# A change to a kernel

A Trainium2 kernel in raw Bass. Each change is traced through the code before it is run; then its result is given, and at the end why.

## The inputs

The reference program's inputs, by name, type and shape:

~~~text
L0_attn_hidden_states: float32 [2, 1024, 256]
L0_attn_W_attn: float32 [256, 768]
L0_attn_b_attn: float32 [768]
L0_attn_W_proj: float32 [256, 256]
L0_attn_b_proj: float32 [256]
L0_ffn_router_w: float32 [8, 256]
L0_ffn_wg: float32 [8, 256, 176]
L0_ffn_wu: float32 [8, 256, 176]
L0_ffn_wd: float32 [8, 176, 256]
L0_ffn_sg: float32 [256, 352]
L0_ffn_su: float32 [256, 352]
L0_ffn_sd: float32 [352, 256]
L1_attn_x_r: float32 [1, 1, 256]
L1_attn_x_w: float32 [1, 1, 256]
L1_attn_x_k: float32 [1, 1, 256]
L1_attn_x_v: float32 [1, 1, 256]
L1_attn_x_a: float32 [1, 1, 256]
L1_attn_x_g: float32 [1, 1, 256]
L1_attn_w0: float32 [1, 1, 256]
L1_attn_w1: float32 [256, 64]
L1_attn_w2: float32 [64, 256]
L1_attn_a0: float32 [1, 1, 256]
L1_attn_a1: float32 [256, 64]
L1_attn_a2: float32 [64, 256]
L1_attn_v0: float32 [1, 1, 256]
L1_attn_v1: float32 [256, 32]
L1_attn_v2: float32 [32, 256]
L1_attn_g1: float32 [256, 128]
L1_attn_g2: float32 [128, 256]
L1_attn_k_k: float32 [1, 1, 256]
L1_attn_k_a: float32 [1, 1, 256]
L1_attn_r_k: float32 [4, 64]
L1_attn_W_r: float32 [256, 256]
L1_attn_W_k: float32 [256, 256]
L1_attn_W_v: float32 [256, 256]
L1_attn_W_o: float32 [256, 256]
L1_attn_gn_scale: float32 [4, 64]
L1_attn_gn_offset: float32 [4, 64]
L1_ffn_Wg: float32 [2, 256]
L1_ffn_W0a: float32 [512, 256]
L1_ffn_b0a: float32 [512]
L1_ffn_W0b: float32 [256, 512]
L1_ffn_b0b: float32 [256]
L1_ffn_W1a: float32 [512, 256]
L1_ffn_b1a: float32 [512]
L1_ffn_W1b: float32 [256, 512]
L1_ffn_b1b: float32 [256]
~~~

## The kernel

This version passes the check below. Parts that the changes do not touch are left out, as marked.

~~~python
from contextlib import ExitStack
import numpy as np
import concourse.bass as bass
from concourse import mybir
ALU = mybir.AluOpType
ACT = mybir.ActivationFunctionType
AX = mybir.AxisListType
F32 = mybir.dt.float32
BF16 = mybir.dt.bfloat16
U32 = mybir.dt.uint32
ds = bass.ds
P = 128
B, S, E = 2, 1024, 256
TILES = B * S // P
TPB = S // P
EH = E // P
HEADS, HD = 32, 8
# ... lines 18 to 27 left out
        self.eng, self.sem, self.done, self.round = eng, sem, 0, None
    def loop(self, i, each):
        self.round, self.each, self.start = i, each, self.done
    def end(self, rounds):
        assert self.done - self.start == self.each, self.done - self.start
        self.round, self.done = None, self.start + self.each * rounds
    def mark(self, ins):
        ins.then_inc(self.sem, 1)
        self.done += 1
        return self.done
    def wait(self, mark=None):
        mark = self.done if mark is None else mark
        self.eng.wait_ge(self.sem, mark if self.round is None else self.round * self.each + mark)
    def link(self, ins):
        self.mark(ins)
        self.wait()
def layernorm_stats(nc, tag, x, mean, rstd, eps):
    with ExitStack() as ctx:
        sb = lambda n, s, d=F32: ctx.enter_context(nc.sbuf_tensor(tag + n, s, d))
        sem = lambda n: ctx.enter_context(nc.semaphore(tag + n))
        stats = sb("stats", [P, TILES, 6])
        half, diff, var, std = (sb(n, [P, TILES]) for n in ("half", "diff", "var", "std"))
        chain_s, var_ready, std_ready = sem("chain"), sem("var_ready"), sem("std_ready")
# ... lines 51 to 69 left out
            def _(act):
                act.wait_ge(var_ready, 1)
                act.activation(std[:, :], var[:, :], ACT.Sqrt, bias=eps[:, 0:1]).then_inc(std_ready, 1)
def qkv_phase(nc, x, mean, rstd, ident, w, bias, qparts, kparts, v):
    with ExitStack() as ctx:
        sb = lambda n, s, d=F32: ctx.enter_context(nc.sbuf_tensor("qkv_" + n, s, d))
        ps = lambda n, s, d=F32: ctx.enter_context(nc.psum_tensor("qkv_" + n, s, d))
        sem = lambda n: ctx.enter_context(nc.semaphore("qkv_" + n))
        xn = [sb(f"xn{b}", [P, E]) for b in range(B)]
        xt = [sb(f"xt{b}", [P, EH, P]) for b in range(B)]
# ... lines 80 to 95 left out
                def low(t, b):
                    dve.wait_ge(s["mid_ready"], t * B + b + 1)
                    for n, buf in enumerate((qparts, kparts)):
                        dve.tensor_tensor(parts_at(t, buf, 2, b),
                                          rest[b][:, n * E:(n + 1) * E].rearrange("p (g c) -> p g c", g=GPB),
                                          parts_at(t, buf, 1, b), ALU.subtract)
# ... lines 102 to 138 left out
            def _(pool):
                with pool.Fori(0, TPB) as t:
                    for b in range(B):
                        pool.wait_ge(s["rest_ready"], (t * B + b) * 2 + 2)
                        for n, buf in enumerate((qparts, kparts)):
                            last = pool.tensor_copy(parts_at(t, buf, 1, b),
                                                    rest[b][:, n * E:(n + 1) * E].rearrange("p (g c) -> p g c", g=GPB))
                        last.then_inc(s["mid_ready"], 1)
# ... lines 147 to 161 left out
ROWS = 64
PRODUCTS = 6
SHIFT_ROW = PRODUCTS * HD
# ... lines 165 to 167 left out
STEPS = [(c, kt) for c in range(NQC) for kt in KEY_ORDER[c]]
# ... lines 169 to 181 left out
        for _ in range(count):
# ... lines 183 to 187 left out
        step = []
# ... lines 189 to 207 left out
        after = [n for n, e in enumerate(step) if e[0] in ("scores", "turn", "pv", "out")
                 and not any(x == ("turn", 1) for x in step[n + 1:])]
# ... lines 210 to 219 left out
SHARED = ("turn", "shift", "out")
# ... lines 221 to 223 left out
    before = sum(e[0] in SHARED for e in events[:n])
    first, second, full = shared_uses("m"), shared_uses("sm"), shared_uses("psm")
# ... lines 226 to 232 left out
        sb = lambda n, s, d=F32: ctx.enter_context(nc.sbuf_tensor("at_" + n, s, d))
        ps = lambda n, s, d=F32: ctx.enter_context(nc.psum_tensor("at_" + n, s, d))
        sem = lambda n: ctx.enter_context(nc.semaphore("at_" + n))
# ... lines 236 to 263 left out
            def program(eng):
                slot(eng, -1, 1, "m")
                slot(eng, 0, 0, "sm")
                with eng.Fori(0, UNITS // 2 - 2) as r:
                    slot(eng, r * 2 + 1, 1, "psm")
                    slot(eng, r * 2 + 2, 0, "psm")
                slot(eng, UNITS - 3, 1, "psm")
                slot(eng, UNITS - 2, 0, "psm")
                slot(eng, UNITS - 1, 1, "ps")
                slot(eng, UNITS, 0, "p")
# ... lines 274 to 431 left out
                    def link(ins):
                        ins.then_inc(s["pool_chain"], 1)
                        base[0] = base[0] + 1
                        pool.wait_ge(s["pool_chain"], base[0])
# ... lines 436 to 455 left out
            def _(dve):
                dve.memset(block_max[:, :, :], NEG)
                for i in range(2):
                    dve.memset(vs[i][:, :, :, HD + 1:32], 0.0)
                    dve.memset(vs[i][:, :, :, HD:HD + 1], 1.0)
# ... lines 461 to 475 left out
            def _(pe):
                slots(tensor_slot)(pe)
            @block.scalar
            def _(act):
                slots(scalar_slot)(act)
            @block.vector
            def _(dve):
                slots(vector_slot)(dve)
            @block.gpsimd
            def _(pool):
                build_stack(pool, 0)
                slots(pool_slot)(pool)
            @block.sync
            def _(sp):
                slots(sync_slot)(sp)
def project_attention(nc, attn, x, bias, ident, w):
    with ExitStack() as ctx:
        sb = lambda n, s, d=F32: ctx.enter_context(nc.sbuf_tensor("pa_" + n, s, d))
        ps = lambda n, s, d=F32: ctx.enter_context(nc.psum_tensor("pa_" + n, s, d))
        sem = lambda n: ctx.enter_context(nc.semaphore("pa_" + n))
# ... lines 496 to 505 left out
            def _(pool):
                pool.sem_inc(turn_psum, B)
                pool.sem_inc(proj_used, B)
                with pool.Fori(0, TPB) as t:
                    for b in range(B):
                        pool.wait_ge(turn_psum, t * B + b + 1)
                        pool.tensor_copy(tile[b][:, :].rearrange("p (g c) -> p g c", g=GPB),
                                         attn[:, b * GPB:(b + 1) * GPB, ds(t, 1), :].rearrange("p g t c -> p (g t) c")
                                         ).then_inc(tile_ready, 1)
                        pool.tensor_tensor(x_tile(t, b), x_tile(t, b), bias[:, :], ALU.add).then_inc(biased, 1)
# ... lines 516 to 531 left out
            def _(act):
                with act.Fori(0, TPB) as t:
                    for b in range(B):
                        act.wait_ge(turn_psum, t * B + b + 1 + B)
                        act.copy(turned[b][:, :, :], p_turn[b][:, 0:E].rearrange("p (h c) -> p h c", h=EH)
                                 ).then_inc(turn_ready, 1)
            @block.vector
            def _(dve):
                with dve.Fori(0, TPB) as t:
                    for b in range(B):
                        dve.wait_ge(proj_ready, t * B + b + 1)
                        dve.wait_ge(biased, t * B + b + 1)
                        dve.tensor_tensor(x_tile(t, b), p_proj[b][:, 0:E], x_tile(t, b), ALU.add
                                          ).then_inc(proj_used, 1)
def normalise_and_turn(nc, tag, x, mean, rstd, ident, xt):
    with ExitStack() as ctx:
        sb = lambda n, s, d=F32: ctx.enter_context(nc.sbuf_tensor(tag + n, s, d))
        ps = lambda n, s, d=F32: ctx.enter_context(nc.psum_tensor(tag + n, s, d))
        sem = lambda n: ctx.enter_context(nc.semaphore(tag + n))
# ... lines 551 to 553 left out
        with nc.Block() as block:
            @block.vector
            def _(dve):
                dve.sem_inc(turned, 2)
                dve.sem_inc(taken, 2)
                with dve.Fori(0, TILES // 4) as r:
                    for i in range(4):
                        if i % 2 == 0:
                            dve.wait_ge(turned, r * 2 + i // 2 + 1)
                        dve.tensor_scalar(xn[i][:, :], x[:, ds(r * 4 + i, 1), :].rearrange("p a e -> p (a e)"),
                                          mean[:, ds(r * 4 + i, 1)], rstd[:, ds(r * 4 + i, 1)],
                                          ALU.subtract, ALU.mult).then_inc(xn_ready, 1)
# ... lines 566 to 577 left out
            def _(act):
                with act.Fori(0, TILES // 4) as r:
                    for j in range(2):
                        act.wait_ge(turned, r * 2 + j + 3)
                        act.copy(xt[:, :, ds(r, 1), 1 + 2 * j * P:1 + 2 * (j + 1) * P].rearrange("p h r c -> p (h r) c"),
                                 p_turn[j][:, :].rearrange("p (h c) -> p h c", h=EH)).then_inc(taken, 1)
# ... lines 584 to 586 left out
TB = 512
NB = B * S // TB
SLICES = EXPERTS + 1
def router_phase(nc, xt, wr, ident, ident16, priority, gates_t):
    with ExitStack() as ctx:
        sb = lambda n, s, d=F32: ctx.enter_context(nc.sbuf_tensor("ro_" + n, s, d))
        ps = lambda n, s, d=F32: ctx.enter_context(nc.psum_tensor("ro_" + n, s, d))
        sem = lambda n: ctx.enter_context(nc.semaphore("ro_" + n))
# ... lines 595 to 597 left out
        row = {n: sb(n, [P, TILES]) for n in "top sum first top2 first2 total inv".split()}
# ... lines 599 to 602 left out
        chain_s, logits_ready, logits_in, tok_ready, shifted_ready, exp_ready, parts_ready, gates_ready = (
            sem(n) for n in "chain logits_ready logits_in tok_ready shifted_ready exp_ready parts_ready gates_ready".split())
        def rows(name):
            return row[name][:, :].unsqueeze(2).to_broadcast(T3)
        with nc.Block() as block:
# ... lines 608 to 625 left out
            def _(act):
                act.wait_ge(logits_ready, 1)
                act.copy(logits_t[:, :, :], p_logits[0:EXPERTS, :, :]).then_inc(logits_in, 1)
                act.wait_ge(shifted_ready, 1)
                act.activation(work["gate"][:, :, :], work["shifted"][:, :, :], ACT.Exp).then_inc(exp_ready, 1)
                act.wait_ge(gates_ready, 1)
                act.copy(gates_t[:, :], p_gates[:, :].bitcast(BF16)[0:3 * SLICES, :])
            @block.vector
            def _(dve):
# ... lines 635 to 648 left out
                dve.tensor_tensor(w["shifted"], tok, rows("top"), ALU.subtract).then_inc(shifted_ready, 1)
                dve.wait_ge(exp_ready, 1)
# ... lines 651 to 665 left out
                dve.tensor_tensor(parts[:, :, 2, 0:EXPERTS], w["rest"], parts[:, :, 1, 0:EXPERTS],
                                  ALU.subtract).then_inc(parts_ready, 1)
def moe_phase(nc, x, xt, gates_t, select, w_gate, w_up, w_down):
    with ExitStack() as ctx:
        sb = lambda n, s, d=F32: ctx.enter_context(nc.sbuf_tensor("moe_" + n, s, d))
        ps = lambda n, s, d=F32: ctx.enter_context(nc.psum_tensor("moe_" + n, s, d))
        sem = lambda n: ctx.enter_context(nc.semaphore("moe_" + n))
# ... lines 673 to 677 left out
        gate_ready, up_ready, sel_ready, act_ready, prod_ready, hidden_ready, down_ready, down_used = (
            sem(n) for n in "gate_ready up_ready sel_ready act_ready prod_ready hidden_ready down_ready down_used".split())
        def rows(m):
            return min(P, WIDTH - m * P)
        with nc.Block() as block:
            @block.tensor
            def _(pe):
                with pe.Fori(0, NB) as n:
                    def down(m):
# ... lines 687 to 711 left out
            def _(act):
                with act.Fori(0, NB) as n:
                    for m in range(MT):
                        k, i = rows(m), m % 2
                        act.wait_ge(gate_ready, n * MT + m + 1)
                        if m >= 2:
                            act.wait_ge(prod_ready, n * MT + m - 1)
                        act.activation(act_out[i][0:k, :], p_gate[i][0:k, :], ACT.Silu).then_inc(act_ready, 1)
            @block.vector
            def _(dve):
                dve.sem_inc(down_used, 1)
                with dve.Fori(0, NB) as n:
# ... lines 724 to 734 left out
                                          ALU.mult).then_inc(hidden_ready, 1)
                    dve.wait_ge(down_ready, n * MT + MT)
                    tiles = x[:, ds(n * 4, 4), :]
                    dve.tensor_tensor(tiles, p_down[:, :, :], tiles, ALU.add).then_inc(down_used, 1)
RH, RN = 4, 64
L = 64
KAPPA = float(np.exp(-0.5))
CPB = TB // L
# ... lines 743 to 914 stand in the diff
    return {n: i + 1 for i, n in enumerate(names)} | {"each": len(names)}
INNER = [m for m in LEVELS if m > 1]
PE_MARKS = marks_of("turn", "a1", "a2", "a3", "w0", *[f"{k}{m}" for m in INNER for k in ("z", "xz", "zy")
                                                      if not (k == "xz" and m == INNER[-1])],
                    "ta", "r", "yv", "gh0", "gh1", "ys0", "hop0", "ys1", "hop1")
DVE_MARKS = marks_of("a1e", "a1o", "a2e", "a2o", "x1e", "x1o", "x1", "y1m", "y1",
                     *[f"{k}{m}" for m in INNER for k in ("z", "x", "y") if not (k == "x" and m == INNER[-1])],
                     "r", "gh0", "g0", "gh1", "g1", "st0a", "st0", "st1a", "st1")
ACT_MARKS = marks_of("tok", "w0", "ta", "y")
def recurrence_phase(nc, data, ident, masks, level_masks, level1_t, head_ones, yt):
    with ExitStack() as ctx:
        sb = lambda n, s, d=F32: [ctx.enter_context(nc.sbuf_tensor(f"rc_{n}{b}", s, d)) for b in range(B)]
        sem = lambda n: [ctx.enter_context(nc.semaphore(f"rc_{n}{b}")) for b in range(B)]
        bank = [[ctx.enter_context(nc.psum_tensor(f"rc_bank{b}_{i}", [P, 512], F32)) for i in range(4)] for b in range(B)]
        bt, kt, vt = sb("bt", [P, EH, P]), sb("kt", [P, EH, P]), sb("vt", [P, EH, P])
# ... lines 930 to 939 left out
        made, dve_did, act_did, staged = sem("made"), sem("dve_did"), sem("act_did"), sem("staged")
        def flat(t):
            return t[:, :, :, :].rearrange("p h n c -> p h (n c)")
        def src(name, t, b):
# ... lines 944 to 953 left out
        with nc.Block() as block:
            @block.tensor
            def _(pe):
# ... lines 957 to 974 left out
                def a2(t, b):
# ... lines 976 to 987 left out
                def w0(t, b):
# ... lines 989 to 1007 left out
                def ta_(t, b):
                    pe_wait(pe, t, b, dve=f"y{INNER[-1]}", act="w0")
# ... lines 1010 to 1025 left out
                def gh_(c):
                    def stage(t, b):
                        dst, rows = bank[b][(3, 0)[c]], slice(c * L, (c + 1) * L)
                        for half in range(EH):
                            cols = slice(half * P, (half + 1) * P)
                            at = half * 2 * P
# ... lines 1032 to 1070 left out
            def _(dve):
                def did(b, ins):
                    ins.then_inc(dve_did[b], 1)
# ... lines 1074 to 1129 left out
                def advance(c):
                    def stage(t, b):
                        need(t, b, f"hop{c}")
                        dst = state[1 - c][b]
# ... lines 1134 to 1182 left out
                    pool.tensor_copy(ar[b][:, :, 0:P], src("at", t, b))
                    pool.tensor_copy(ar[b][:, :, P:2 * P], src("rt", t, b))
                    pool.tensor_copy(vt[b][:, :, :], src("vt", t, b))
                    pool.tensor_copy(kt[b][:, :, :], src("kt", t, b))
                    pool.tensor_copy(bt[b][:, :, :], src("bt", t, b)).then_inc(staged[b], 1)
# ... lines 1188 to 1196 left out
        sb = lambda n, s, d=F32: ctx.enter_context(nc.sbuf_tensor("gp_" + n, s, d))
        ps = lambda n, s, d=F32: ctx.enter_context(nc.psum_tensor("gp_" + n, s, d))
        sem = lambda n: ctx.enter_context(nc.semaphore("gp_" + n))
# ... lines 1200 to 1205 left out
        def v_(name, h):
            return vec[:, h, VEC[name]:VEC[name] + 1]
# ... lines 1208 to 1239 left out
FT = FFN // P
TIE = 2.0 ** -25
def switch_phase(nc, xt, w_switch, ident, masks):
    with ExitStack() as ctx:
        sb = lambda n, s, d=F32: ctx.enter_context(nc.sbuf_tensor("sw_" + n, s, d))
        ps = lambda n, s, d=F32: ctx.enter_context(nc.psum_tensor("sw_" + n, s, d))
        sem = lambda n: ctx.enter_context(nc.semaphore("sw_" + n))
# ... lines 1247 to 1252 left out
        with nc.Block() as block:
# ... lines 1254 to 1266 left out
            def _(act):
                act.wait_ge(logits_ready, 1)
                act.copy(logits_t[:, :, :], p_logits[0:2, :, :]).then_inc(logits_in, 1)
            @block.vector
            def _(dve):
                c = Chain(dve, chain_s)
                dve.wait_ge(tok_ready, 1)
                c.link(dve.tensor_copy(tok[:, :, :].rearrange("p t e -> p (t e)"), p_tok[:, 0:2 * TILES]))
                c.link(dve.tensor_tensor(lead[:, :], tok[:, :, 1], tok[:, :, 0], ALU.subtract))
                dve.tensor_scalar(masks[:, :, 1], lead[:, :], TIE, None, ALU.is_gt)
                dve.tensor_scalar(masks[:, :, 0], lead[:, :], TIE, None, ALU.is_le)
def switched_ffn_phase(nc, x, xt, masks, w_in, b_in, w_out, b_out):
    with ExitStack() as ctx:
        sb = lambda n, s, d=F32: ctx.enter_context(nc.sbuf_tensor("ff_" + n, s, d))
        ps = lambda n, s, d=F32: ctx.enter_context(nc.psum_tensor("ff_" + n, s, d))
        sem = lambda n: ctx.enter_context(nc.semaphore("ff_" + n))
# ... lines 1283 to 1285 left out
        in_ready, hidden_ready, out_ready, out_used, biased, chain_s = (
            sem(n) for n in "in_ready hidden_ready out_ready out_used biased chain".split())
        HT = 2 * FT
        TPN = TB // P
        with nc.Block() as block:
            @block.tensor
            def _(pe):
                pe.sem_inc(out_used, 2)
                with pe.Fori(0, NB) as n:
                    def out(m):
                        e = m // FT
                        pe.wait_ge(hidden_ready, n * HT + m + 1)
                        if m % FT == 0:
                            pe.wait_ge(out_used, n * 2 + e + 1)
                        for t in range(TPN):
                            mm = pe.matmul(p_out[e][:, t, :], hidden[m % 2][:, t * P:(t + 1) * P], w_out[:, m, :],
                                           start=m % FT == 0 and t % 2 == 0, stop=m % FT == FT - 1,
                                           skip_group_check=True)
                        mm.then_inc(out_ready, 1)
                    for m in range(HT):
                        if m >= 2:
                            pe.wait_ge(hidden_ready, n * HT + m - 1)
# ... lines 1308 to 1316 left out
            def _(act):
                act.sem_inc(out_ready, 2)
                with act.Fori(0, NB) as n:
                    for m in range(HT):
                        act.wait_ge(in_ready, n * HT + m + 1)
                        act.wait_ge(out_ready, n * HT + m + 1)
                        act.activation(hidden[m % 2][:, :], p_in[m % 2][:, :], ACT.Gelu if m < FT else ACT.Relu,
                                       bias=b_in[:, m:m + 1]).then_inc(hidden_ready, 1)
            @block.vector
            def _(dve):
                c = Chain(dve, chain_s)
                with dve.Fori(0, NB) as n:
                    c.loop(n, 4 * TPN)
                    at = lambda t: x[:, ds(n * TPN + t, 1), :].rearrange("p a e -> p (a e)")
                    mask = lambda t, e: masks[:, ds(n * TPN + t, 1), e]
                    for e in range(2):
                        for t in range(TPN):
                            if e:
                                c.wait(t + 1)
                            c.mark(dve.scalar_tensor_tensor(at(t), b_out[:, e, :], mask(t, e), at(t), ALU.mult, ALU.add))
                    for e in range(2):
                        dve.wait_ge(out_ready, n * HT + (e + 1) * FT + 2)
                        for t in range(TPN):
                            c.wait((1 + e) * TPN + t + 1)
                            c.mark(dve.scalar_tensor_tensor(at(t), p_out[e][:, t, :], mask(t, e), at(t), ALU.mult, ALU.add))
                        c.wait()
                        dve.sem_inc(out_used, 1)
def start_loads(nc, done, pairs):
    with nc.Block() as block:
        @block.sync
        def _(sp):
            for dst, src in pairs:
                sp.dma_start(dst, src).then_inc(done, 16)
    return len(pairs)
def finish_loads(nc, done, count):
    with nc.Block() as block:
        @block.sync
        def _(sp):
            sp.wait_ge(done, count * 16)
def halves(dram):
    return dram.rearrange("(h p) n -> p h n", p=P)
def two_blocks_program(nc, d, out):
    with ExitStack() as ctx:
        def sb_in(scope):
            return lambda n, s, dt=F32: scope.enter_context(nc.sbuf_tensor(n, s, dt))
        sb, sem = sb_in(ctx), lambda n: ctx.enter_context(nc.semaphore(n))
        start_loaded, moe_loaded, mix_loaded, rec_loaded, ffn_loaded, stored = (
            sem(n) for n in "start_loaded moe_loaded mix_loaded rec_loaded ffn_loaded stored".split())
# ... lines 1365 to 1367 left out
        head_ones = sb("head_ones", [P, P])
        vec = sb("vec", [P, EH, len(VECTORS) + 1])
        vec_in = vec[:, :, 0:len(VECTORS)]
        with ExitStack() as block0:
# ... lines 1372 to 1375 left out
            with ExitStack() as attention:
# ... lines 1377 to 1383 left out
                with ExitStack() as projection:
                    sbp = sb_in(projection)
                    w_qkv, b_qkv = sbp("w_qkv", [P, EH, 3 * E]), sbp("b_qkv", [P, 3 * E])
                    count = start_loads(nc, start_loaded, [
# ... lines 1388 to 1399 left out
                        def _(dve):
                            dve.memset(eps[:, :], EPS)
                            dve.tensor_copy(ident16[:, :], ident[:, :])
                            dve.tensor_copy(causal16[:, :], causal[:, :])
                            dve.tensor_copy(anticausal16[:, :], anticausal[:, :])
                            dve.tensor_scalar(b_qkv[:, 0:E], b_qkv[:, 0:E], HD ** -0.5, None, ALU.mult)
# ... lines 1406 to 1413 left out
            count = start_loads(nc, moe_loaded, [
# ... lines 1415 to 1420 left out
            xt = sb0("xt_moe", [P, EH, NB, TB + 1])
            gates_t = sb0("gates_t", [3 * SLICES, B * S], BF16)
            normalise_and_turn(nc, "nt2_", x, mean, rstd, ident, xt)
            router_phase(nc, xt, w_router, ident, ident16, priority, gates_t)
            finish_loads(nc, moe_loaded, count)
            with nc.Block() as block:
                @block.vector
                def _(dve):
                    dve.tensor_copy(select[:, :], select32[:, :])
            moe_phase(nc, x, xt, gates_t, select, w_gate, w_up, w_down)
        w_out = sb("w_out", [P, EH, E])
        data = {n: sb(n, [P, EH, NB, TB]) for n in "rt at bt kt vt gt bonus".split()}
        data["chunk_decay"] = sb("chunk_decay", [P, EH, NB, CPB])
        data["yt"] = data["vt"]
        with ExitStack() as mixing:
            sbm = sb_in(mixing)
            weights = {n: sbm("w_" + n, [P, EH, k]) for n, k in
# ... lines 1438 to 1451 stand in the diff
                sbr("chunk_masks", [P, 2 * P]), sbr("level_masks", [P, len(LEVELS), P]), sbr("level1_t", [P, P]))
            count = start_loads(nc, rec_loaded, [(chunk_masks[:, :], d["chunk_masks"]),
                                                 (level_masks[:, :, :], d["level_masks"]), (level1_t[:, :], d["level1_t"])])
            finish_loads(nc, rec_loaded, count)
            recurrence_phase(nc, data, ident, chunk_masks, level_masks, level1_t, head_ones, data["yt"])
        w_switch = sb("w_switch", [P, EH, 2])
        w_in, b_in = sb("w_in", [P, EH, 2 * FFN]), sb("b_in", [P, 2 * FT])
        w_back, b_back = sb("w_back", [P, 2 * FT, E]), sb("b_back", [P, 2, E])
        branch, xt = sb("branch", [P, TILES, 2]), sb("xt_ffn", [P, EH, NB, TB + 1])
        count = start_loads(nc, ffn_loaded, [
            (w_switch[:, :, :], halves(d["w_switch"])), (w_in[:, :, :], halves(d["ffn_in"])), (b_in[:, :], d["ffn_b_in"]),
            (w_back[:, :, :], halves(d["ffn_back"])), (b_back[:, :, :], d["ffn_b_back"])])
        gate_and_project(nc, data, vec, w_out, x)
# ... lines 1465 to 1471 left out
            def _(sp):
                sp.dma_start(out.rearrange("(t p) e -> p t e", p=P), x[:, :, :]).then_inc(stored, 16)
                sp.wait_ge(stored, 16)
def shape_constants():
    p = np.arange(P)
    f = np.float32
    key = np.arange(TPB)[None] * P + p[:, None]
    abias = np.stack([SLOPE * (kt * P + p - (c * QC + QC // 2)) for c in range(NQC) for kt in range(TPB)], 1)
    shift0 = [SLOPE * (QC * (t * P // QC) + QC // 2) for t in range(TPB)]
    line = (SLOPE * key).astype(f)
    high = (line.view(np.uint32) & 0xffff0000).view(f)
    row, col = p[:, None], p[None]
    same = row // L == col // L
    joins = [(row // (2 * m) == col // (2 * m)) & (row % (2 * m) >= m) & (col % (2 * m) < m) for m in LEVELS]
    hidden_slice = np.minimum(np.arange(WIDTH) // HIDDEN, EXPERTS)
    select = np.tile(hidden_slice[None] == np.arange(SLICES)[:, None], (3, 1))
    consts = dict(
# ... lines 1489 to 1494 stand in the diff
    return {n: np.ascontiguousarray(a, dtype=f) for n, a in consts.items()}
def kernel(**inputs):
    import concourse.bacc as bacc
    from concourse.bass_utils import run_bass_kernel_spmd
    def on_every_row(a):
        return np.broadcast_to(a, (P,) + a.shape)
    def side_by_side(a):
        return a.transpose(1, 0, 2).reshape(a.shape[1], -1)
    z = {n: np.asarray(a) for n, a in inputs.items()}
    a0, f0 = (lambda n: z["L0_attn_" + n]), (lambda n: z["L0_ffn_" + n])
    a1, f1 = (lambda n: z["L1_attn_" + n]), (lambda n: z["L1_ffn_" + n])
    arrays = shape_constants()
    arrays |= dict(
        x=a0("hidden_states").reshape(B * S, E), w_qkv=a0("W_attn"), b_qkv=on_every_row(a0("b_attn")),
# ... lines 1509 to 1513 left out
        w_out=a1("W_o"), w_switch=f1("Wg").T,
# ... lines 1515 to 1521 left out
    for name, a in arrays.items():
        a = np.ascontiguousarray(a)
        feeds[f"in_{name}_dram"] = a
        dram[name] = nc.dram_tensor(f"in_{name}_dram", a.shape, mybir.dt.from_np(a.dtype), kind="ExternalInput").ap()
# ... lines 1526 to 1529 left out
~~~

## The check

Each version is built for the chip and then run in the instruction-level simulator with its race detector on. The run must end, and the outputs must be finite and agree with the reference within bounds. A version can fail by a data race, a semaphore race, a deadlock, NaN or inf, wrong values, a read of memory that it has not written, or a refusal by the build. The simulator fills memory that was never written with NaN and refuses most reads of bytes that still belong to an earlier tile. The race detector takes semaphore waits and drains, with what follows from them, as order. Queue order serves between TensorE's matmuls and transposes, except in the row-tile case below; on another engine it does not order a compute instruction's write after an earlier compute instruction's read, whatever the distance. It also counts as data races, when nothing orders them, two engines on one PSUM bank and 32-partition quadrant, reads included; two matmuls from different row tiles of one tiling mode into one bank and quadrant; and two Pool instructions in which different Q7 cores both read or both write the same 16 partitions, the cores being counted from each operand's start partition. A wait on an engine's compute instruction covers its earlier compute instructions. Most reads of SBUF or PSUM bytes last written under another tensor's name are refused, padding included.

## Change 1, to the kernel above

~~~diff
--- before.py
+++ after.py
@@ -743,172 +743,249 @@
 VECTORS = "x_w x_a x_g x_r x_v x_k w0 a0 k_k k_a r_k gn_scale gn_offset".split()
 VEC = {n: i for i, n in enumerate(VECTORS + ["keep_a"])}
 MIXES = "w a g r v k".split()
-def time_mix_phase(nc, xt, vec, weights, head_ones, chunk_carry, out):
+def time_mix_phase(nc, xt, vec, weights, head_spread, head_columns, head_ones, chunk_carry, out):
     with ExitStack() as ctx:
         sb = lambda n, s, d=F32: ctx.enter_context(nc.sbuf_tensor("tm_" + n, s, d))
         ps = lambda n, s, d=F32: ctx.enter_context(nc.psum_tensor("tm_" + n, s, d))
         sem = lambda n: ctx.enter_context(nc.semaphore("tm_" + n))
         HT = [P, EH, TB]
+        QT = TB // 2
         xx = sb("xx", HT)
         xm = [sb(f"xm{i}", HT) for i in range(2)]
         low_w, low_a, low_g = sb("low_w", [64, TB]), sb("low_a", [64, TB]), sb("low_g", [P, TB])
-        sig, aa, cum, kn, sq, up = (sb(n, HT) for n in ("sig", "aa", "cum", "kn", "sq", "up"))
+        cum, kn, sq, up, coef = (sb(n, HT) for n in ("cum", "kn", "sq", "up", "coef"))
+        norm = sb("norm", [P, QT])
         down = sb("down", [P, EH, CPB, L + 1])
         p_low = [ps(f"p_low{i}", [P, TB]) for i in range(2)]
         p_full = [ps(f"p_full{i}", HT) for i in range(2)]
         p_sum = ps("p_sum", HT)
-        s = {n: sem(n) for n in ("chain mix_ready mix_used low_ready full_ready full_used block_done cum_ready "
-                                 "sq_ready sum_ready clamp_ready root_ready rk_ready exp_ready act_chain").split()}
+        s = {n: sem(n) for n in ("chain mix_ready mix_used low_ready full_ready full_used cum_ready sq_ready "
+                                 "small_ready clamp_ready root_ready inv_ready spread_ready spread_used rk_ready "
+                                 "bonus_ready bonus_used exp_ready bt_ready at_done scaled").split()}
         full = lambda t: t[:, :, :]
-        blk = lambda t, n: t[:, :, ds(n, 1), :].rearrange("p h n c -> p (h n) c")
-        bump = {"chunks": lambda t: t.rearrange("p h (c l) -> p h c l", l=L)}
+        blk = lambda name, n: out[name][:, :, ds(n, 1), :].rearrange("p h n c -> p (h n) c")
+        chunks = lambda t: t.rearrange("p h (c l) -> p h c l", l=L)
         def v_(name, h):
             return vec[:, h, VEC[name]:VEC[name] + 1]
         def half_of(name, h, n):
             return out[name][:, h, ds(n, 1), :].rearrange("p n c -> p (n c)")
+        def rounds(step):
+            def program(eng):
+                step(eng, 0, None)
+                with eng.Fori(0, NB - 1) as n:
+                    step(eng, n + 1, n)
+                step(eng, None, NB - 1)
+            return program
         with nc.Block() as block:
             @block.vector
             def _(dve):
                 c = Chain(dve, s["chain"])
-                dve.sem_inc(s["mix_used"], 2)
-                dve.sem_inc(s["full_used"], 2)
-                dve.sem_inc(s["block_done"], 1)
+                for name, count in (("mix_used", 2), ("full_used", 2), ("bonus_used", 1), ("bonus_ready", 1),
+                                    ("exp_ready", 2), ("at_done", 1), ("scaled", 1)):
+                    dve.sem_inc(s[name], count)
                 c.link(dve.memset(down[:, :, :, 0:1], 1.0))
                 c.link(dve.memset(xt[:, :, :, 0:1], 0.0))
                 c.link(dve.tensor_copy(xt[:, :, 1::2, 0], xt[:, :, 0::2, TB]))
                 c.link(dve.tensor_scalar(vec[:, :, VEC["keep_a"]:VEC["keep_a"] + 1], vec[:, :, VEC["k_a"]:VEC["k_a"] + 1],
                                          -1.0, 1.0, ALU.mult, ALU.add))
-                with dve.Fori(0, NB) as n:
-                    c.loop(n, 24)
-                    now = xt[:, :, ds(n, 1), 1:].rearrange("p h n c -> p (h n) c")
-                    before = xt[:, :, ds(n, 1), 0:TB].rearrange("p h n c -> p (h n) c")
-                    c.link(dve.tensor_tensor(full(xx), before, now, ALU.subtract))
-                    for i, name in enumerate(MIXES):
-                        dve.wait_ge(s["mix_used"], n * 6 + i + 1)
+                def step(front, back):
+                    m, n = front, back
+                    def mix(i):
+                        if m is None:
+                            return
+                        dve.wait_ge(s["mix_used"], m * 6 + i + 1)
                         for h in range(EH):
-                            mix = dve.scalar_tensor_tensor(
-                                xm[i % 2][:, h, :], xx[:, h, :], v_("x_" + name, h),
-                                xt[:, h, ds(n, 1), 1:].rearrange("p n c -> p (n c)"), ALU.mult, ALU.add)
+                            ins = dve.scalar_tensor_tensor(
+                                xm[i % 2][:, h, :], xx[:, h, :], v_("x_" + MIXES[i], h),
+                                xt[:, h, ds(m, 1), 1:].rearrange("p n c -> p (n c)"), ALU.mult, ALU.add)
                             if h == 0:
-                                c.mark(mix)
-                        mix.then_inc(s["mix_ready"], 1)
-                    dve.wait_ge(s["full_used"], n * 6 + 3)
-                    c.link(dve.tensor_tensor_scan(cum[:, 0, :], chunk_carry[:, :], sig[:, 0, :], 0.0, ALU.mult, ALU.add))
-                    dve.tensor_tensor_scan(cum[:, 1, :], chunk_carry[:, :], sig[:, 1, :], 0.0, ALU.mult,
-                                           ALU.add).then_inc(s["cum_ready"], 1)
-                    dve.wait_ge(s["full_used"], n * 6 + 4)
+                                c.mark(ins)
+                        ins.then_inc(s["mix_ready"], 1)
+                    if m is not None:
+                        c.wait()
+                        dve.wait_ge(s["mix_ready"], m * 6) if not isinstance(m, int) else None
+                        difference = c.mark(dve.tensor_tensor(
+                            full(xx), xt[:, :, ds(m, 1), 0:TB].rearrange("p h n c -> p (h n) c"),
+                            xt[:, :, ds(m, 1), 1:].rearrange("p h n c -> p (h n) c"), ALU.subtract))
+                    if n is not None:
+                        dve.wait_ge(s["exp_ready"], n * 2 + 2)
+                        dve.wait_ge(s["full_used"], n * 6 + 3)
+                        for h in range(EH):
+                            ins = dve.tensor_tensor_scan(cum[:, h, :], chunk_carry[:, :], half_of("bonus", h, n), 0.0,
+                                                         ALU.mult, ALU.add)
+                            if h == 0:
+                                c.mark(ins)
+                        ins.then_inc(s["cum_ready"], 1)
+                    if m is not None:
+                        c.wait(difference)
+                    mix(0)
+                    mix(1)
+                    if n is not None:
+                        dve.wait_ge(s["bonus_ready"], n + 1)
+                        dve.wait_ge(s["full_used"], n * 6 + 4)
+                        for h in range(EH):
+                            c.mark(dve.tensor_scalar(coef[:, h, :], half_of("bt", h, n), v_("k_a", h), v_("keep_a", h),
+                                                     ALU.mult, ALU.add))
+                        dve.wait_ge(s["full_used"], n * 6 + 8)
+                        for h in range(EH):
+                            c.mark(dve.tensor_scalar(kn[:, h, :], half_of("kt", h, n), v_("k_k", h), None, ALU.mult))
+                        c.wait()
+                        dve.tensor_tensor(full(sq), full(kn), full(kn), ALU.mult).then_inc(s["sq_ready"], 1)
+                        c.mark(dve.tensor_tensor(blk("kt", n), full(coef), blk("kt", n), ALU.mult))
+                    mix(2)
+                    if n is not None:
+                        c.wait()
+                        for h in range(EH):
+                            ins = dve.scalar_tensor_tensor(coef[:, h, :], half_of("rt", h, n), v_("r_k", h),
+                                                           half_of("kt", h, n), ALU.mult, ALU.mult)
+                            if h == 0:
+                                c.mark(ins)
+                        ins.then_inc(s["rk_ready"], 1)
+                    mix(3)
+                    if n is not None:
+                        dve.wait_ge(s["small_ready"], n + 1)
+                        dve.tensor_scalar(norm[:, :], p_sum[:, 0, 0:QT], 1e-24, None, ALU.max).then_inc(s["clamp_ready"], 1)
+                    mix(4)
+                    if n is not None:
+                        dve.wait_ge(s["root_ready"], n + 1)
+                        dve.reciprocal(norm[:, :], norm[:, :]).then_inc(s["inv_ready"], 1)
+                    mix(5)
+                    if n is not None:
+                        dve.wait_ge(s["spread_ready"], n + 1)
+                        dve.tensor_tensor(full(kn), full(kn), full(p_sum), ALU.mult).then_inc(s["spread_used"], 1)
+                        dve.wait_ge(s["spread_used"], n + 1)
+                        dve.tensor_tensor(blk("bt", n), full(kn), blk("bt", n), ALU.mult).then_inc(s["bt_ready"], 1)
+                        dve.wait_ge(s["exp_ready"], n * 2 + 4)
+                        for h in range(EH):
+                            c.mark(dve.scalar_tensor_tensor(
+                                out["at"][:, h, ds(n, 1), :].rearrange("p n (c l) -> p (n c) l", l=L),
+                                kn[:, h, :].rearrange("p (c l) -> p c l", l=L), -1.0, down[:, h, :, 0:L],
+                                ALU.mult, ALU.mult))
+                        c.mark(dve.tensor_copy(out["chunk_decay"][:, :, ds(n, 1), :].rearrange("p h n c -> p (h n) c"),
+                                               down[:, :, :, L]))
+                        c.wait()
+                        dve.sem_inc(s["at_done"], 1)
+                        dve.wait_ge(s["bonus_ready"], n + 2)
+                        dve.tensor_tensor(blk("bonus", n), full(p_sum), blk("vt", n), ALU.mult).then_inc(s["bonus_used"], 1)
+                step(0, None)
+                with dve.Fori(0, NB - 1) as n:
+                    c.loop(n, 7 + 10)
+                    step(n + 1, n)
+                c.end(NB - 1)
+                step(None, NB - 1)
+            @block.gpsimd
+            def _(pool):
+                with pool.Fori(0, NB) as n:
+                    pool.wait_ge(s["exp_ready"], n * 2 + 4)
+                    pool.wait_ge(s["rk_ready"], n + 1)
+                    pool.tensor_tensor(chunks(blk("rt", n)), chunks(blk("rt", n)), down[:, :, :, 1:], ALU.mult)
+                    pool.tensor_tensor(blk("kt", n), blk("kt", n), full(up), ALU.mult)
+                    pool.wait_ge(s["bt_ready"], n + 1)
+                    pool.tensor_tensor(blk("bt", n), blk("bt", n), full(up), ALU.mult).then_inc(s["scaled"], 1)
+            def tensor_step(pe, m, n):
+                def first(i):
+                    if m is None:
+                        return
+                    name = MIXES[i]
+                    pe.wait_ge(s["mix_ready"], m * 6 + i + 1)
+                    if i < 3:
+                        rows = {"w": 64, "a": 64, "g": P}[name]
+                        for h in range(EH):
+                            mm = pe.matmul(p_low[i % 2][0:rows, :], weights[name + "1"][:, h, :], xm[i % 2][:, h, :],
+                                           start=h == 0, stop=h == EH - 1)
+                    else:
+                        pe.wait_ge(s["full_used"], m * 6 + i + 1)
+                        for o in range(EH):
+                            for h in range(EH):
+                                mm = pe.matmul(p_full[i % 2][:, o, :], weights[name][:, h, o * P:(o + 1) * P],
+                                               xm[i % 2][:, h, :], start=h == 0, stop=h == EH - 1)
+                    mm.then_inc(s["mix_used"], 1)
+                def second(i):
+                    if m is None:
+                        return
+                    pe.wait_ge(s["low_ready"], m * 3 + i + 1)
+                    pe.wait_ge(s["full_used"], m * 6 + i + 1)
+                    low, w = ((low_w, weights["w2"]), (low_a, weights["a2"]), (low_g, weights["g2"]))[i]
+                    for o in range(EH):
+                        mm = pe.matmul(p_full[i % 2][:, o, :], w[:, o * P:(o + 1) * P], low[:, :], start=True, stop=True)
+                    mm.then_inc(s["full_ready"], 1)
+                first(0)
+                first(1)
+                if n is not None:
+                    pe.wait_ge(s["sq_ready"], n + 1)
+                    pe.wait_ge(s["bonus_used"], n + 1)
                     for h in range(EH):
-                        c.link(dve.tensor_scalar(xx[:, h, :], aa[:, h, :], v_("k_a", h), v_("keep_a", h), ALU.mult, ALU.add))
-                    dve.wait_ge(s["full_used"], n * 6 + 8)
-                    c.link(dve.tensor_scalar(kn[:, 0, :], half_of("kt", 0, n), v_("k_k", 0), None, ALU.mult))
-                    c.link(dve.tensor_scalar(kn[:, 1, :], half_of("kt", 1, n), v_("k_k", 1), None, ALU.mult))
-                    c.mark(dve.tensor_tensor(full(xx), full(xx), blk(out["kt"], n), ALU.mult))
-                    dve.tensor_tensor(full(sq), full(kn), full(kn), ALU.mult).then_inc(s["sq_ready"], 1)
-                    dve.wait_ge(s["sum_ready"], n * 2 + 1)
-                    dve.tensor_scalar(full(sq), full(p_sum), 1e-24, None, ALU.max).then_inc(s["clamp_ready"], 1)
-                    c.wait()
-                    dve.wait_ge(s["mix_used"], n * 6 + 8)
-                    c.link(dve.scalar_tensor_tensor(xm[0][:, 0, :], half_of("rt", 0, n), v_("r_k", 0), xx[:, 0, :], ALU.mult, ALU.mult))
-                    dve.scalar_tensor_tensor(xm[0][:, 1, :], half_of("rt", 1, n), v_("r_k", 1), xx[:, 1, :], ALU.mult,
-                                             ALU.mult).then_inc(s["rk_ready"], 1)
-                    dve.wait_ge(s["root_ready"], n + 1)
-                    c.link(dve.reciprocal(full(sq), full(sq)))
-                    c.link(dve.tensor_tensor(full(kn), full(kn), full(sq), ALU.mult))
-                    dve.wait_ge(s["exp_ready"], n * 2 + 1)
-                    c.link(dve.tensor_tensor(bump["chunks"](blk(out["rt"], n)), bump["chunks"](blk(out["rt"], n)), down[:, :, :, 1:], ALU.mult))
+                        for j in range(2):
+                            g = 32 * (2 * h + j)
+                            mm = pe.matmul(p_sum[g:g + 32, 0, 0:QT], head_columns[:, :], sq[:, h, j * QT:(j + 1) * QT],
+                                           start=True, stop=True, skip_group_check=True)
+                    mm.then_inc(s["small_ready"], 1)
+                second(0)
+                first(2)
+                second(1)
+                second(2)
+                if n is not None:
+                    pe.wait_ge(s["inv_ready"], n + 1)
                     for h in range(EH):
-                        c.link(dve.scalar_tensor_tensor(
-                            out["at"][:, h, ds(n, 1), :].rearrange("p n (c l) -> p (n c) l", l=L),
-                            kn[:, h, :].rearrange("p (c l) -> p c l", l=L), -1.0, down[:, h, :, 0:L], ALU.mult, ALU.mult))
-                    c.link(dve.tensor_copy(out["chunk_decay"][:, :, ds(n, 1), :].rearrange("p h n c -> p (h n) c"),
-                                           down[:, :, :, L]))
-                    c.link(dve.tensor_tensor(full(aa), full(kn), full(aa), ALU.mult))
-                    dve.wait_ge(s["exp_ready"], n * 2 + 2)
-                    c.link(dve.tensor_tensor(blk(out["bt"], n), full(aa), full(up), ALU.mult))
-                    c.link(dve.tensor_tensor(blk(out["kt"], n), full(xx), full(up), ALU.mult))
-                    dve.wait_ge(s["sum_ready"], n * 2 + 2)
-                    c.link(dve.tensor_tensor(blk(out["bonus"], n), full(p_sum), blk(out["vt"], n), ALU.mult))
-                    dve.sem_inc(s["block_done"], 1)
-                c.end(NB)
+                        for j in range(2):
+                            mm = pe.matmul(p_sum[:, h, j * QT:(j + 1) * QT], head_spread[:, 2 * h + j, :], norm[:, :],
+                                           start=True, stop=True, skip_group_check=True)
+                    mm.then_inc(s["spread_ready"], 1)
+                first(3)
+                if n is not None:
+                    pe.wait_ge(s["spread_used"], n + 1)
+                    pe.wait_ge(s["rk_ready"], n + 1)
+                    for o in range(EH):
+                        mm = pe.matmul(p_sum[:, o, :], head_ones[:, :], coef[:, o, :], start=True, stop=True)
+                    mm.then_inc(s["bonus_ready"], 1)
+                first(4)
+                first(5)
             @block.tensor
             def _(pe):
-                with pe.Fori(0, NB) as n:
-                    def first(i):
-                        name = MIXES[i]
-                        pe.wait_ge(s["mix_ready"], n * 6 + i + 1)
-                        if i < 3:
-                            m = {"w": 64, "a": 64, "g": P}[name]
-                            for h in range(EH):
-                                mm = pe.matmul(p_low[i % 2][0:m, :], weights[name + "1"][:, h, :], xm[i % 2][:, h, :],
-                                               start=h == 0, stop=h == EH - 1)
-                        else:
-                            pe.wait_ge(s["full_used"], n * 6 + i + 1)
-                            for o in range(EH):
-                                for h in range(EH):
-                                    mm = pe.matmul(p_full[i % 2][:, o, :], weights[name][:, h, o * P:(o + 1) * P],
-                                                   xm[i % 2][:, h, :], start=h == 0, stop=h == EH - 1)
-                        mm.then_inc(s["mix_used"], 1)
-                    def second(i):
-                        pe.wait_ge(s["low_ready"], n * 3 + i + 1)
-                        pe.wait_ge(s["full_used"], n * 6 + i + 1)
-                        low, w = ((low_w, weights["w2"]), (low_a, weights["a2"]), (low_g, weights["g2"]))[i]
-                        for o in range(EH):
-                            mm = pe.matmul(p_full[i % 2][:, o, :], w[:, o * P:(o + 1) * P], low[:, :], start=True, stop=True)
-                        mm.then_inc(s["full_ready"], 1)
-                    def head_sums(src):
-                        for o in range(EH):
-                            mm = pe.matmul(p_sum[:, o, :], head_ones[:, :], src[:, o, :], start=True, stop=True)
-                        mm.then_inc(s["sum_ready"], 1)
-                    first(0)
-                    first(1)
-                    second(0)
-                    first(2)
-                    second(1)
-                    second(2)
-                    for i in (3, 4, 5):
-                        first(i)
-                    pe.wait_ge(s["sq_ready"], n + 1)
-                    head_sums(sq)
-                    pe.wait_ge(s["clamp_ready"], n + 1)
-                    pe.wait_ge(s["rk_ready"], n + 1)
-                    head_sums(xm[0])
-            @block.scalar
-            def _(act):
-                with act.Fori(0, NB) as n:
-                    def low(i, dst, func):
-                        act.wait_ge(s["mix_used"], n * 6 + i + 3)
-                        src = p_low[i % 2][0:dst.shape[0], :]
-                        ins = act.copy(dst[:, :], src) if func is None else act.activation(dst[:, :], src, func)
-                        ins.then_inc(s["low_ready"], 1)
-                    def take(i, dst, bias=None):
-                        if i < 3:
-                            act.wait_ge(s["full_ready"], n * 3 + i + 1)
-                        else:
-                            act.wait_ge(s["mix_used"], n * 6 + i + 3)
-                        if bias is None:
-                            act.copy(dst, p_full[i % 2][:, :, :]).then_inc(s["full_used"], 1)
-                        else:
-                            act.activation(dst[:, 0, :], p_full[i % 2][:, 0, :], ACT.Sigmoid, bias=v_(bias, 0))
-                            act.activation(dst[:, 1, :], p_full[i % 2][:, 1, :], ACT.Sigmoid, bias=v_(bias, 1)
-                                           ).then_inc(s["full_used"], 1)
-                    act.wait_ge(s["block_done"], n + 1)
-                    low(0, low_w, ACT.Tanh)
-                    low(1, low_a, None)
-                    take(0, sig, "w0")
-                    low(2, low_g, ACT.Sigmoid)
-                    take(1, aa, "a0")
-                    take(2, blk(out["gt"], n))
-                    take(3, blk(out["rt"], n))
-                    take(4, blk(out["vt"], n))
-                    take(5, blk(out["kt"], n))
-                    act.wait_ge(s["clamp_ready"], n + 1)
-                    act.activation(full(sq), full(sq), ACT.Sqrt).then_inc(s["root_ready"], 1)
+                rounds(tensor_step)(pe)
+            def scalar_step(act, m, n):
+                def low(i, dst, func):
+                    act.wait_ge(s["mix_used"], m * 6 + i + 3)
+                    src = p_low[i % 2][0:dst.shape[0], :]
+                    ins = act.copy(dst[:, :], src) if func is None else act.activation(dst[:, :], src, func)
+                    ins.then_inc(s["low_ready"], 1)
+                def take(i, dst, bias=None):
+                    if i < 3:
+                        act.wait_ge(s["full_ready"], m * 3 + i + 1)
+                    else:
+                        act.wait_ge(s["mix_used"], m * 6 + i + 3)
+                    if bias is None:
+                        act.copy(blk(dst, m), p_full[i % 2][:, :, :]).then_inc(s["full_used"], 1)
+                    else:
+                        act.activation(half_of(dst, 0, m), p_full[i % 2][:, 0, :], ACT.Sigmoid, bias=v_(bias, 0))
+                        act.activation(half_of(dst, 1, m), p_full[i % 2][:, 1, :], ACT.Sigmoid, bias=v_(bias, 1)
+                                       ).then_inc(s["full_used"], 1)
+                if n is not None:
                     act.wait_ge(s["cum_ready"], n + 1)
+                    act.wait_ge(s["at_done"], n + 1)
+                    act.wait_ge(s["scaled"], n + 1)
                     for h in range(EH):
                         ins = act.activation(down[:, h, :, 1:], cum[:, h, :].rearrange("p (c l) -> p c l", l=L),
                                              ACT.Exp, scale=-KAPPA)
                     ins.then_inc(s["exp_ready"], 1)
                     act.activation(full(up), full(cum), ACT.Exp, scale=KAPPA).then_inc(s["exp_ready"], 1)
+                if m is not None:
+                    low(0, low_w, ACT.Tanh)
+                    low(1, low_a, None)
+                    take(0, "bonus", "w0")
+                    low(2, low_g, ACT.Sigmoid)
+                    take(1, "bt", "a0")
+                if n is not None:
+                    act.wait_ge(s["clamp_ready"], n + 1)
+                    act.activation(norm[:, :], norm[:, :], ACT.Sqrt).then_inc(s["root_ready"], 1)
+                if m is not None:
+                    take(2, "gt")
+                    take(3, "rt")
+                    take(4, "vt")
+                    take(5, "kt")
+            @block.scalar
+            def _(act):
+                rounds(scalar_step)(act)
 LEVELS = [1 << i for i in range(L.bit_length() - 1)]
 HALF_CHUNKS = P // L
 def marks_of(*names):
@@ -1438,14 +1515,16 @@
                        (("w1", 64), ("a1", 64), ("g1", P), ("r", E), ("k", E), ("v", E))}
             weights |= {n: sbm("w_" + n, [k, E]) for n, k in (("w2", 64), ("a2", 64), ("g2", P))}
             carry = sbm("carry", [P, TB])
+            head_spread, head_columns = sbm("head_spread", [P, 2 * EH, P]), sbm("head_columns", [P, 32])
             xt = sbm("xt_mix", [P, EH, NB, TB + 1])
             count = start_loads(nc, mix_loaded, [
                 (w[:, :, :], halves(d["mix_" + n])) if len(w.shape) == 3 else (w[:, :], d["mix_" + n])
-                for n, w in weights.items()] + [(carry[:, :], d["carry"]), (w_out[:, :, :], halves(d["w_out"]))])
+                for n, w in weights.items()] + [(carry[:, :], d["carry"]), (head_spread[:, :, :], d["head_spread"]),
+                                           (head_columns[:, :], d["head_columns"]), (w_out[:, :, :], halves(d["w_out"]))])
             layernorm_stats(nc, "ln3_", x, mean, rstd, eps)
             normalise_and_turn(nc, "nt3_", x, mean, rstd, ident, xt)
             finish_loads(nc, mix_loaded, count)
-            time_mix_phase(nc, xt, vec, weights, head_ones, carry, data)
+            time_mix_phase(nc, xt, vec, weights, head_spread, head_columns, head_ones, carry, data)
         with ExitStack() as recurrence:
             sbr = sb_in(recurrence)
             chunk_masks, level_masks, level1_t = (
@@ -1489,6 +1568,7 @@
         ident=np.eye(P), causal=np.where(col <= row, 0, NEG), anticausal=np.where(row <= col, 0, NEG),
         abias=abias, shift0=np.tile(shift0, (P, 1)), key_alibi=np.stack([high, line - high], -1),
         head_ones=row // RN == col // RN, priority=np.tile(EXPERTS - np.arange(EXPERTS), (P, 1)), select=select,
+        head_spread=p[:, None, None] == 32 * np.arange(2 * EH)[:, None] + p // RN, head_columns=p[:, None] // RN == np.arange(32)[None],
         carry=np.tile(np.arange(TB) % L != 0, (P, 1)),
         chunk_masks=np.concatenate([same & (row < col), same & (row <= col)], 1),
         level_masks=np.stack(joins, 1), level1_t=joins[0].T)
~~~

### Trace

1. Hunk 1 rewrites `time_mix_phase`.
   - Blocks are pipelined as `step(front, back)`: (0, None), then three loop trips (n+1, n), then (None, 3).
   - `sig` and `aa` go; sigmoids land in `out["bonus"]` and `out["bt"]`. `coef` and `norm` are added.
   - Norm sums go to four 32-partition groups of `p_sum` bank 0 and are spread back by `head_spread`.
   - Pool scales rt, kt and bt by `down` and `up`. Many semaphores are renamed or added, and `block_done` goes.

   Hunk 2 allocates and loads `head_spread` and `head_columns`. Hunk 3 defines both constants.

2. Constants and shapes. `head_spread[p,k,c]` is `p == 32*k + c//64`, broadcast from (128,1,1) against (4,128): (128,4,128), which matches the tile. `head_columns` is (128,32). Both are in the `mix_loaded` list, and `finish_loads` waits for the full count before the phase. Per partition, SBUF loses one 4096-byte HT buffer net and gains 1024+2048+128 bytes, so it shrinks. PSUM stays at 2+4+2 = 8 banks.

3. Chain counts. Four links give 4. `step(0, None)` marks the difference and six mixes: 7 more, so 11. A loop trip's back marks are scan 1, coef 2, kn 2, kt 1, rk 1, at 2, chunk_decay 1: 10. With 7 in front that is 17, equal to `c.loop(n, 7 + 10)`, so the assertion in `end` holds. On trip 1 the first `c.wait()` asks 17+11 = 28, exactly trip 0's last mark. After the loop `done` is 11+51 = 62.

4. Can the engines deadlock? Trip n=0, m=1.
   - DVE scan needs `exp_ready` 2 (initial) and `full_used` 3 (take 0 of block 0). Mixes 0 and 1 need `mix_used` 7 and 8, from block 0's firsts 4 and 5.
   - kn needs `full_used` 8, all six takes of block 0. Then `sq_ready` rises.
   - PE does first(0), first(1), then small on `sq_ready` 1 and `bonus_used` 1. Mix(2) needs only first(0). second(0) needs `low_ready` 4; Act low(0) follows exps gated by `cum_ready` 1, `at_done` 1 and `scaled` 1.
   - Clamp needs small; mix(4) needs first(2), which needs mix(2). `root_ready` needs Act past take(1), hence second(1), which needs low(1) and `full_used` 8.
   - The critical point is mix(5): `mix_used` 12 means first(3), behind the spread, which waits for `inv_ready`. DVE issues `dve.reciprocal(...)` before `mix(5)`, so that cycle is open.
   - first(3) needs mix(3), already issued. Bonus needs `spread_used`, raised before DVE waits for `bonus_ready` 2.

   The middle trip n=1, m=2 adds 6 to the mix and take counts and 1 to the rest; Act's `at_done` 2 and `scaled` 2 come from block 0. In the last step (None, 3), mixes and firsts return, and all takes of block 3 were made in the preceding Act step. No cycle found.

5. Do initial increments make a semaphore race? `exp_ready` starts at 2 from DVE; Act adds only after `cum_ready`, which follows DVE's wait for 2. `scaled` starts at 1; Pool adds only after Act's exps, which follow Act's wait. `at_done`, `bonus_used` and `bonus_ready` have the same dependence: each later increment follows the wait for the previous value. `mix_used` and `full_used` receive additions only downstream of `mix_ready`, after the initial increments.

6. DVE writes after its own reads.
   - xx: `c.wait()` and `dve.wait_ge(s["mix_ready"], m * 6)` cover all earlier mixes.
   - kn: the previous at reads are covered by the `c.wait()` before `at_done`.
   - kt in place: the wait after the kn marks covers kn's reads and coef's writes. coef's reuse for r·k follows another `c.wait()` covering the kt product.
   - kn times `p_sum` comes after the wait that covers sq. The bt product waits for `spread_used` n+1, its own producer.
   - bonus overwrites the sigmoid after the scan: the waits after kn cover the scan.

7. Cross-engine reuse.
   - cum: `exp_ready` n*2+2 covers both exps of block n-1.
   - `down` and `up`: Act waits for `at_done` and `scaled`; the latter is on Pool's last instruction and covers the rt and kt products.
   - coef: PE's reading ended at `bonus_ready` n+1. sq: PE's reading ended at the previous `small_ready`. norm: DVE waited for the previous `spread_ready`.
   - low_w: Act's next low(0) waits for a later PE first(0), which covers the earlier second(0). p_low: PE passes `low_ready` for each slot before rewriting it.
   - p_full: `full_used` m*6+i+1 means the take two earlier has ended.

8. Is Pool too early on rt or kt? It waits for `exp_ready` n*2+4 and `rk_ready` n+1. The latter covers DVE's reads of both rt halves and the kt write. bt waits for `bt_ready`. Every operand begins at partition 0, so Q7 cores keep their own partitions, and all operands are SBUF, as the Trainium skill's GPSIMD page requires.

9. p_sum. Small writes `p_sum[g:g+32, 0, 0:QT]` for g = 0, 32, 64, 96, all with K=128, hence no different row tiles. The PSUM page of the Trainium skill allows these quadrants as independent groups. Clamp reads exactly those 128 partitions by 256 columns, all written. Spread waits for `inv_ready` (clamp finished); bonus waits for `spread_used`; the next small waits for `bonus_used`. No two engines meet in the bank. In spread, the second `start=True` in a bank clears bits, not data, and nothing accumulates, so column half 0 survives.

10. Values. Unused rows of each 32-group hold 0, clamp to 1e-24, root 1e-12, reciprocal 1e12: finite, and multiplied by zeros in `head_spread`. Row 32*(2h+j)+head returns to partitions of that head and column half j. kt becomes coef·k, then times `up`; the bonus uses the unscaled rt and kt; at uses the normalised kn times `down[0:L]`; bt is kn·a·up. These equal the old formulas.

11. Uninitialised bytes: `down` column 0 comes from the memset and the rest from Act before `exp_ready`; sigmoids are read only after `full_used`. `ds(n + 1, 1)` resembles the affine indices already built. How column tile positions are set on `pe.matmul` is inside the builder and not shown.

12. Weighing: no fault was found. The riskiest new access is Pool's in-place rt and kt scaling beside DVE's r·k read; `pool.wait_ge(s["rk_ready"], n + 1)` closes it. What remains is builder acceptance of 32-partition outputs and an unseen ordering detail. The forecast is a pass.

Verdict before the run: it passes the check (chance of passing: 85 in 100).

### Result

The version passed the check.

## Why change 1 passed

A near version failed with a data race:

~~~text
PsumBankConflict: PSUM bank conflict (core 0): PE WRITE(tm_p_sum) and the earlier PE WRITE(tm_p_sum) both use PSUM bank 6, partitions 0-31, and nothing orders them: the earlier instruction is PE instruction #4809 and engine PE is only synchronized with PE instructions through #4806. PSUM collision: two Tensor Engine matmuls from different row tiles (stationary operands at SBUF partitions 0 and 32, tiling mode 32x128) write the same PSUM bank quadrant (partitions 0-127 and 0-127) without ordering. The PE array runs different row tiles of one tiling mode concurrently; on trn2 this is NRT error 1004 (PSUM_COLLISION) at 4 or more fp32 columns per matmul and silently wrong sums at 1-2 columns.
[cut]
~~~

From that version to this one:

~~~diff
--- before.py
+++ after.py
@@ -929,7 +929,6 @@
                     for h in range(EH):
                         for j in range(2):
-                            g = 32 * (2 * h + j)
-                            mm = pe.matmul(p_sum[:, h, j * QT:(j + 1) * QT], head_spread[g:g + 32, :], norm[g:g + 32, :],
-                                           start=True, stop=True, skip_group_check=True, tile_position=(g, 0))
+                            mm = pe.matmul(p_sum[:, h, j * QT:(j + 1) * QT], head_spread[:, 2 * h + j, :], norm[:, :],
+                                           start=True, stop=True, skip_group_check=True)
                     mm.then_inc(s["spread_ready"], 1)
                 first(3)
@@ -1517,9 +1516,9 @@
             weights |= {n: sbm("w_" + n, [k, E]) for n, k in (("w2", 64), ("a2", 64), ("g2", P))}
             carry = sbm("carry", [P, TB])
-            head_spread, head_columns = sbm("head_spread", [P, P]), sbm("head_columns", [P, 32])
+            head_spread, head_columns = sbm("head_spread", [P, 2 * EH, P]), sbm("head_columns", [P, 32])
             xt = sbm("xt_mix", [P, EH, NB, TB + 1])
             count = start_loads(nc, mix_loaded, [
                 (w[:, :, :], halves(d["mix_" + n])) if len(w.shape) == 3 else (w[:, :], d["mix_" + n])
-                for n, w in weights.items()] + [(carry[:, :], d["carry"]), (head_spread[:, :], d["head_spread"]),
+                for n, w in weights.items()] + [(carry[:, :], d["carry"]), (head_spread[:, :, :], d["head_spread"]),
                                            (head_columns[:, :], d["head_columns"]), (w_out[:, :, :], halves(d["w_out"]))])
             layernorm_stats(nc, "ln3_", x, mean, rstd, eps)
@@ -1570,5 +1569,5 @@
         abias=abias, shift0=np.tile(shift0, (P, 1)), key_alibi=np.stack([high, line - high], -1),
         head_ones=row // RN == col // RN, priority=np.tile(EXPERTS - np.arange(EXPERTS), (P, 1)), select=select,
-        head_spread=p[:, None] % 32 == p[None] // RN, head_columns=p[:, None] // RN == np.arange(32)[None],
+        head_spread=p[:, None, None] == 32 * np.arange(2 * EH)[:, None] + p // RN, head_columns=p[:, None] // RN == np.arange(32)[None],
         carry=np.tile(np.arange(TB) % L != 0, (P, 1)),
         chunk_masks=np.concatenate([same & (row < col), same & (row <= col)], 1),
~~~

The fragile place is the spread: two matmuls per `h`, for `j` 0 and 1, each writing a `QT`-wide half of `p_sum[:, h, ...]`, which is one bank (`TB` fp32 columns, 2048 bytes). Nothing orders the pair but the queue.

The near version took `head_spread[g:g + 32, :]` and `norm[g:g + 32, :]` with `tile_position=(g, 0)`, so for `h` 0 the stationary operands start at partitions 0 and 32. Its message names exactly that: row tiles 0 and 32, mode 32x128, `tm_p_sum`, bank 6. The pair is likely `j` 0 and `j` 1 of `h` 0.

The rule is in the message and in the PSUM page: different row tiles may not access one bank at the same time, and software must order them. Disjoint columns do not help.

Here `head_spread[:, 2 * h + j, :]` and `norm[:, :]` contract over all 128 partitions. There is one row tile, and queue order between TensorE instructions serves. The selection of rows moved into the constant, `p == 32 * k + c // 64`, which is zero on every other row. Those zeros meet finite numbers: all 128 rows of `norm` are written from `p_sum[:, 0, 0:QT]` and clamped at 1e-24, so the largest reciprocal is about 1e12.

On a chip. No chip run of this version is shown, and a pass in the simulator leaves that open.

The trace in hindsight. The forecast was right. Steps 3, 4, 6 and 7, on counts, cycles and reuse, carried it. One clause is false: step 4 says that the middle trip adds "1 to the rest", but per trip the `exp_ready` waits rise by 2 and the `low_ready` and `full_ready` waits by 3; its conclusion of no cycle stands. Recounted: 11 + 17 = 28 and 11 + 51 = 62; 1024 + 2048 + 128 = 3200 bytes against 4096 freed.

Step 9 argued "hence no different row tiles" for the small sums only; for the spread it discussed only its wait and the cleared bits. The place where the near version broke was thus closed by the code but not named, though step 10 did show that the unused rows are finite and multiplied by zeros.

Step 11 left the builder's column tile positions open; the pass settles that the build accepts the 32-partition outputs. Step 12 ranked Pool's scaling as riskiest, and `rk_ready` does close it.

To carry over. When small-K matmuls write parts of one PSUM bank, check where each stationary operand starts in SBUF: different row tiles of one tiling mode that write one bank and quadrant need an order that queue position does not give, even at disjoint columns. Where they are replaced by full-K matmuls with zero weights, check that every added moving row is written and finite.
